# A change to a kernel

A Trainium2 kernel in Tile for eight cores. Each change is traced through the code before it is run; then its result is given, and at the end why.

## The inputs

From the reference program:

~~~python
kernel_name = 'mk_adj_preln_d2_adj_r2_c30c23'
~~~

The reference program's inputs, by name, type and shape, before any split over the cores:

~~~text
x: bfloat16 [8, 1024, 128]
adj: bfloat16 [1024, 1024]
L0_gnn_W: bfloat16 [128, 128]
L0_gnn_b_lin: bfloat16 [128]
L0_gnn_b: bfloat16 [128]
L1_gnn_Wc: bfloat16 [128, 128]
L1_gnn_bc: bfloat16 [128]
L1_gnn_g1: bfloat16 [128]
L1_gnn_be1: bfloat16 [128]
L1_gnn_Wq: bfloat16 [128, 128]
L1_gnn_Wk: bfloat16 [128, 128]
L1_gnn_Wv: bfloat16 [128, 128]
L1_gnn_Wo: bfloat16 [128, 128]
L1_gnn_bo: bfloat16 [128]
L1_gnn_g2: bfloat16 [128]
L1_gnn_be2: bfloat16 [128]
L1_gnn_W1: bfloat16 [128, 256]
L1_gnn_b1: bfloat16 [256]
L1_gnn_W2: bfloat16 [256, 128]
L1_gnn_b2: bfloat16 [128]
L1_gnn_g3: bfloat16 [128]
L1_gnn_be3: bfloat16 [128]
~~~

## The kernel

This version passes the check below. Parts that the changes do not touch are left out, as marked.

~~~python
from concourse import bass, mybir
from concourse.masks import make_identity
from concourse.libnrt import ArmIdentity
from concourse.replica_groups import get_dma_mask_from_physical
BF = mybir.dt.bfloat16
F32 = mybir.dt.float32
I32 = mybir.dt.int32
AF = mybir.ActivationFunctionType
ALU = mybir.AluOpType
P = 128
NT = 8
N = 1024
D = 128
H = 4
EPS = 1e-5
L0_SHIFT = 50.0
CHEB_STEPS = 4
RHO = 0.6
WARM = 11
LAG = 6
REP = 32
POOL_MASKS = (16, 18, 20, 23, 25, 27)
CHUNKS = ((0, 4), (4, 2), (6, 2))
def input_shard_spec():
    return {"x": (("core_a", "core_b", "hbm"), None, None)}
def kernel(tc, ins, outs):
    nc = tc.nc
    out = outs[0]
    with (
        tc.tile_pool(name="const", bufs=1) as cp,
        tc.tile_pool(name="work", bufs=2) as wp,
        tc.tile_pool(name="prob", bufs=8) as pp,
        tc.tile_pool(name="small", bufs=4) as sp,
        tc.tile_pool(name="psS", bufs=2, space=bass.MemoryType.PSUM) as psS,
        tc.tile_pool(name="psB", bufs=3, space=bass.MemoryType.PSUM) as psB,
        tc.tile_pool(name="psE", bufs=1, space=bass.MemoryType.PSUM) as psE,
    ):
        def S_ps(dt=F32):
            return psS.tile([P, 1024], dt, name="ps_s", tag="s")
        def S_1(shape, dt=F32):
            return S_ps(dt)[:, 0 : shape[1]]
        def B_ps(shape=(P, 512), dt=F32):
            return psB.tile(list(shape), dt, name="ps_b", tag="b")
        def E_ps(shape=(P, 512), dt=F32):
            return psE.tile(list(shape), dt, name="ps_e", tag="e")
        def const(name, shape, dt=BF):
            return cp.tile(list(shape), dt, name=name)
        x_sb = const("x_sb", [P, NT, D])
        for c, (t0, nb) in enumerate(CHUNKS):
            eng = nc.scalar if c == 0 else nc.sync
            eng.dma_start(out=x_sb[:, t0 : t0 + nb], in_=ins["x"][0, t0 * P : (t0 + nb) * P].rearrange("(p t) d -> p t d", t=nb))
        nc.scalar.preload_act_table_set("natural_log_exp_and_others")
        ident = const("ident", [P, P])
        make_identity(nc, ident[:])
        ones = const("ones", [P, P])
        nc.vector.memset(ones[:], 1.0)
        wide = const("wide", [P, 512])
        nc.vector.memset(wide[:], 0.0)
        ps = E_ps()
        for _ in range(WARM):
            nc.tensor.matmul(ps[:], lhsT=ones[:], rhs=wide[:], start=True, stop=True)
        def keep_warm(ps, n):
            for _ in range(n):
                nc.tensor.matmul(ps[:, 0:512], lhsT=ones[:], rhs=wide[:], start=True, stop=True)
        W0 = const("W0", [P, D])
        nc.sync.dma_start(out=W0[:], in_=ins["L0_gnn_W"][:, :])
        def col(name, key):
            n = ins[key].shape[0] // P
            raw = const(name + "_raw", [P, n])
            nc.sync.dma_start(out=raw[:], in_=ins[key][:].rearrange("(t p) -> p t", p=P))
            t = const(name, [P, n], F32)
            nc.gpsimd.tensor_copy(out=t[:], in_=raw[:])
            return t
        def row(name, key):
            t = const(name, [P, D])
            nc.sync.dma_start(out=t[:], in_=ins[key][:].partition_broadcast(P))
            return t
        A = const("A", [P, NT, N])
# ... lines 79 to 84 left out
        wts = {}
# ... lines 86 to 89 left out
        g1c = col("g1c", "L1_gnn_g1")
        be1c = col("be1c", "L1_gnn_be1")
        bo_c = col("bo_c", "L1_gnn_bo")
        g2c = col("g2c", "L1_gnn_g2")
        be2c = col("be2c", "L1_gnn_be2")
        W1 = const("W1", [P, 256])
        nc.sync.dma_start(out=W1[:], in_=ins["L1_gnn_W1"][:, :])
        W2 = const("W2", [P, 2, D])
        nc.sync.dma_start(out=W2[:], in_=ins["L1_gnn_W2"][:, :].rearrange("(t p) d -> p t d", p=P))
        b1c = col("b1c", "L1_gnn_b1")
        b2c = col("b2c", "L1_gnn_b2")
        g3_r = row("g3_r", "L1_gnn_g3")
        be3_r = row("be3_r", "L1_gnn_be3")
        onesf = const("onesf", [P, P], F32)
# ... lines 104 to 110 left out
        def rsqrt_newton(r, var, nt, between=()):
            def t(name, dt=F32):
                return sp.tile([P, nt], dt, name=name, tag=f"{name}{nt}")
# ... lines 114 to 130 left out
        def ln(dst, src, nt, rstd="act", sides=None):
            st = sp.tile([P, nt, 6], F32, name="st", tag=f"st{nt}")
            mv = sp.tile([P, nt, 2], F32, name="mv", tag=f"mv{nt}")
            for t in range(nt):
                nc.vector.bn_stats(out=st[:, t], in_=src(t))
            for t in range(nt):
                nc.vector.bn_aggr(out=mv[:, t], in_=st[:, t])
            r = sp.tile([P, nt], F32, name="r", tag=f"r{nt}")
            if rstd == "act":
                lv = sp.tile([P, nt], F32, name="lv", tag=f"lv{nt}")
                nc.scalar.activation(out=lv[:], in_=mv[:, :, 1], func=AF.Ln, bias=eps_t[:])
                nc.scalar.activation(out=r[:], in_=lv[:], func=AF.Exp, scale=-0.5)
            elif rstd == "newton":
                rsqrt_newton(r, mv[:, :, 1], nt)
            else:
                ve = sp.tile([P, nt], F32, name="ve", tag=f"ve{nt}")
                nc.vector.tensor_scalar(out=ve[:], in0=mv[:, :, 1], scalar1=EPS, scalar2=None, op0=ALU.add)
                nc.gpsimd.tensor_tensor(out=r[:], in0=ve[:], in1=mhalf[:, 0:nt], op=ALU.pow)
            sides = sides or (nc.vector,) * nt
            if nc.scalar in sides:
                nmr = sp.tile([P, nt], F32, name="nmr", tag=f"nmr{nt}")
                nc.vector.scalar_tensor_tensor(out=nmr[:], in0=mv[:, :, 0], scalar=-1.0, in1=r[:], op0=ALU.mult, op1=ALU.mult)
            for t in range(nt):
                if sides[t] is nc.scalar:
                    nc.scalar.activation(out=dst(t), in_=src(t), func=AF.Identity, scale=r[:, t : t + 1], bias=nmr[:, t : t + 1])
                else:
                    sides[t].tensor_scalar(out=dst(t), in0=src(t), scalar1=mv[:, t, 0:1], scalar2=r[:, t : t + 1],
                                           op0=ALU.subtract, op1=ALU.mult)
        def transposes(src, nt):
            ps = S_ps(BF)
            for t in range(nt):
                nc.tensor.transpose(ps[:, t * P : (t + 1) * P], src(t), ident[:])
            return ps[:, 0 : nt * P]
        def relu_to_cols(dst, ps, t0, nb, eng):
            o = dst[:, t0 * P : (t0 + nb) * P].rearrange("d (p t) -> d t p", t=nb)
            i = ps.rearrange("d (t p) -> d t p", t=nb)
            if eng is nc.scalar:
                nc.scalar.activation(out=o, in_=i, func=AF.Relu)
            else:
                nc.vector.tensor_scalar(out=o, in0=i, scalar1=0.0, scalar2=None, op0=ALU.max)
        sched = tc.manual_schedule(engines={mybir.EngineType.PE})
        sched.__enter__()
        xz = const("xz", [P, NT, D])
        xrT = const("xrT", [P, N])
        hT = [const(f"hT{k}", [P, 512]) for k in range(2)]
        V0 = const("V0", [P, NT, 129])
        nc.gpsimd.memset(V0[:, :, 128:129], 1.0)
        AT = const("AT", [P, NT, N])
        S = const("S", [P, NT, N])
        e = const("e", [P, NT])
        E = const("E", [P, NT, P])
        En = const("En", [P, NT, P])
        cs = const("cs", [P, 2], F32)
        mu4 = const("four_mu", [P, 1], F32)
        xb = const("xb", [P, NT, D], F32)
        y = const("y", [P, NT, D], F32)
        def transpose_A(t):
            ps = B_ps((P, N), BF)
            for j in range(NT):
                nc.tensor.transpose(ps[:, j * P : (j + 1) * P], A[:, t, j * P : (j + 1) * P], ident[:])
            src = ps[:].rearrange("p (j i) -> p j i", j=NT)
            dst = AT[:, :, t * P : (t + 1) * P]
            if t in (1, 4):
                nc.scalar.activation(out=dst, in_=src, func=AF.Copy)
            else:
                nc.vector.tensor_copy(out=dst, in_=src)
        def column_sums(t):
            for j in range(NT):
                nc.tensor.matmul(dps[:, 1, j], lhsT=A[:, t, j * P : (j + 1) * P], rhs=ones[:, 0:REP],
                                 start=(t == 0 and j == 0), stop=(t == NT - 1), skip_group_check=True)
        def row_sums(t):
            for j in range(NT):
                nc.tensor.matmul(dps[:, 0, t], lhsT=AT[:, j, t * P : (t + 1) * P], rhs=ones[:, 0:REP],
                                 start=False, stop=(j == NT - 1), skip_group_check=True)
        pes = []
        def l0_scores(m):
            ps = S_ps()
            for hf in range(2):
                nc.tensor.matmul(ps[:, hf * 512 : hf * 512 + 512], lhsT=hT[m // 4][:, (m % 4) * P : (m % 4 + 1) * P],
                                 rhs=hT[hf][:], start=True, stop=True)
            pe = pp.tile([P, N], BF, name="pe", tag="pe")
            nc.scalar.activation(out=pe[:], in_=ps[:], func=AF.Exp, bias=sh_t[:])
            pes.append(pe)
        def colsum(V, w):
            ps = B_ps((P, w))
            for t in range(NT):
                nc.tensor.matmul(ps[:], lhsT=ones[:], rhs=V(t), start=(t == 0), stop=(t == NT - 1))
            return ps
        for t0 in (0, 4):
            ln(lambda t: xz[:, t0 + t], lambda t: x_sb[:, t0 + t], 4,
               sides=(nc.vector, nc.vector, nc.gpsimd, nc.scalar) if t0 == 0 else (nc.vector, nc.gpsimd, nc.vector, nc.scalar))
        dps = E_ps((P, 2, NT, REP))
        def take_A(t):
            transpose_A(t)
            column_sums(t)
        take_A(0)
        take_A(1)
        for k, (t0, nb) in enumerate(CHUNKS):
# ... lines 229 to 232 left out
        ps = S_ps()
        for hf in range(2):
# ... lines 235 to 244 left out
        for hf in range(2):
# ... lines 246 to 257 left out
        ps = colsum(lambda t: V0[:, t], 129)
# ... lines 259 to 262 left out
        def matvec(v, M):
            ps = E_ps((P, NT, REP))
            for j in range(NT):
                for i in range(NT):
                    nc.tensor.matmul(ps[:, i], lhsT=M[:, j, i * P : (i + 1) * P], rhs=v[:, j : j + 1].broadcast_to([P, REP]),
                                     start=(j == 0 and i == 0), stop=(j == NT - 1), skip_group_check=True)
                if j == 3:
                    yield
            return ps[:, :, 0]
        def eig():
            with tc.high_priority():
                dsb = sp.tile([P, 2, NT], F32, name="dsb", tag="dsb")
                nc.vector.tensor_copy(out=dsb[:], in_=dps[:, :, :, 0])
                ub = sp.tile([P, NT], BF, name="ub", tag="ub")
                nc.vector.tensor_tensor(out=ub[:], in0=dsb[:, 0], in1=dsb[:, 1], op=ALU.add)
                nc.vector.tensor_scalar(out=e[:], in0=dsb[:, 0], scalar1=0.0, scalar2=None, op0=ALU.is_equal)
            yield
            with tc.high_priority():
                tot = E_ps((P, NT))
                nc.tensor.matmul(tot[:], lhsT=ones[:], rhs=ub[:], start=True, stop=True)
                tr = sp.tile([P, 1], F32, name="tr", tag="tr")
                nc.vector.tensor_reduce(out=tr[:], in_=tot[:], axis=mybir.AxisListType.X, op=ALU.add)
                nc.vector.tensor_scalar(out=tr[:], in0=tr[:], scalar1=RHO / N, scalar2=1e-6, op0=ALU.mult, op1=ALU.max)
                nc.vector.reciprocal(out=cs[:, 0:1], in_=tr[:])
                nc.vector.tensor_scalar(out=cs[:, 1:2], in0=cs[:, 0:1], scalar1=2.0, scalar2=None, op0=ALU.mult)
                v_prev = ones[:, 0:NT]
                v_cur = sp.tile([P, NT], BF, name="vk", tag="vk")
                nc.vector.tensor_scalar(out=v_cur[:], in0=ub[:], scalar1=cs[:, 0:1], scalar2=None, op0=ALU.mult)
            yield
            for k in range(CHEB_STEPS):
                with tc.high_priority():
                    u = yield from matvec(v_cur, S)
                    if k < CHEB_STEPS - 1:
                        v_new = sp.tile([P, NT], BF, name="vk", tag="vk")
                        nc.vector.scalar_tensor_tensor(out=v_new[:], in0=u, scalar=cs[:, 1:2], in1=v_prev, op0=ALU.mult, op1=ALU.subtract)
                        v_prev, v_cur = v_cur[:], v_new
                yield
            with tc.high_priority():
                pr = sp.tile([P, 3, NT], F32, name="pr", tag="pr")
                us = sp.tile([P, NT], F32, name="us", tag="us")
                nc.vector.tensor_copy(out=us[:], in_=u)
                nc.vector.tensor_tensor(out=pr[:, 0], in0=v_cur[:], in1=v_cur[:], op=ALU.mult)
                nc.vector.tensor_tensor(out=pr[:, 1], in0=us[:], in1=v_cur[:], op=ALU.mult)
                nc.vector.tensor_tensor(out=pr[:, 2], in0=us[:], in1=us[:], op=ALU.mult)
                dots = E_ps((P, 3 * NT))
                nc.tensor.matmul(dots[:], lhsT=onesf[:], rhs=pr[:].rearrange("p a b -> p (a b)"), start=True, stop=True)
                dd = const("dd", [P, 3], F32)
                nc.vector.tensor_reduce(out=dd[:], in_=dots[:].rearrange("p (a b) -> p a b", a=3), axis=mybir.AxisListType.X, op=ALU.add)
                mu = const("mu", [P, 2], F32)
                nc.vector.reciprocal(out=mu[:, 0:1], in_=dd[:, 0:1])
                nc.vector.tensor_scalar(out=mu[:, 0:1], in0=mu[:, 0:1], scalar1=dd[:, 1:2], scalar2=2e-8, op0=ALU.mult, op1=ALU.add)
                nc.vector.reciprocal(out=mu[:, 1:2], in_=mu[:, 0:1])
                nc.vector.tensor_scalar(out=mu4[:], in0=mu[:, 1:2], scalar1=4.0, scalar2=None, op0=ALU.mult)
        eg = eig()
        step = lambda: next(eg, None)
        step()
        l0_scores(4)
        step()
        l0_scores(5)
        def nat(t):
            t0, nb = next((a, b) for a, b in CHUNKS if a <= t < a + b)
            return bass.ds(t0 * P + t - t0, P, step=nb)
        av = [B_ps((P, 3 * 129)) for _ in range(3)]
        def av_slice(i):
            return av[i // 3][:, (i % 3) * 129 : (i % 3) * 129 + 129]
        def l0_mask(m):
            pm = pp.tile([P, N], BF, name="pm", tag="pm", bufs=4)
            nc.vector.tensor_tensor(out=pm[:], in0=pes[m][:], in1=AT[:, m], op=ALU.mult)
            return pm
        def l0_av(m, pm):
            for i in range(NT):
                nc.tensor.matmul(av_slice(i), lhsT=pm[:, nat(i)], rhs=V0[:, m],
                                 start=(m == 0 and i % 3 == 0), stop=False, skip_group_check=True)
        def add_S(t, eng):
            eng.tensor_tensor(out=S[:, t], in0=A[:, t], in1=AT[:, t], op=ALU.add)
        add_S(6, nc.gpsimd)
        add_S(7, nc.gpsimd)
        nc.gpsimd.tensor_tensor(out=E[:], in0=ident[:].unsqueeze(1).broadcast_to([P, NT, P]),
                                in1=e[:].unsqueeze(2).broadcast_to([P, NT, P]), op=ALU.mult)
        for t0, nb in CHUNKS:
            nc.gpsimd.tensor_copy(out=En[:, t0 : t0 + nb].rearrange("q t p -> q (t p)").rearrange("q (t p) -> q t p", t=nb),
                                  in_=E[:, t0 : t0 + nb].rearrange("q t p -> q (t p)").rearrange("q (p t) -> q t p", t=nb))
        add_S(0, nc.vector)
# ... lines 346 to 354 left out
        for m in range(NT):
            l0_av(m, pms[m])
            if m + 2 < NT:
                pms.append(l0_mask(m + 2))
            if m in (3, 4):
                step()
        for i in range(NT):
            nc.tensor.matmul(av_slice(i), lhsT=En[:, i], rhs=vs0[:], start=False, stop=True, skip_group_check=True)
        step()
        rs = const("rs", [P, NT], F32)
        yz = const("yz", [P, NT, D])
        hxT = const("hxT", [P, N])
        G = const("G", [P, NT, D])
        Gb = const("Gb", [P, NT, D])
        for k in range(3):
            n = min(3, NT - 3 * k)
            nc.vector.reciprocal(out=rs[:, 3 * k : 3 * k + n],
                                 in_=av[k][:, 0 : n * 129].rearrange("p (t d) -> p t d", d=129)[:, :, 128])
        def y_ln(t0):
            for i in range(t0, t0 + 4):
                nc.vector.scalar_tensor_tensor(out=y[:, i], in0=av_slice(i)[:, 0:128], scalar=rs[:, i : i + 1], in1=xb[:, i],
                                               op0=ALU.mult, op1=ALU.add)
            ln(lambda t: yz[:, t0 + t], lambda t: y[:, t0 + t], 4, sides=(nc.scalar, nc.vector, nc.vector, nc.scalar))
        def y_cols(c):
            t0, nb = CHUNKS[c]
            if c == 0:
                ps = transposes(lambda t: yz[:, t0 + t], nb)
            else:
                ps = B_ps((P, nb * P), BF)
                for t in range(nb):
                    nc.tensor.transpose(ps[:, t * P : (t + 1) * P], yz[:, t0 + t], ident[:])
                ps = ps[:]
            relu_to_cols(hxT, ps, t0, nb, nc.scalar if c != 2 else nc.vector)
        def g_half(hf):
            h4 = slice(hf * 4, hf * 4 + 4)
            ps = S_ps()
            for t in range(4):
                nc.tensor.matmul(ps[:, t * P : (t + 1) * P], lhsT=hxT[:, (hf * 4 + t) * P : (hf * 4 + t + 1) * P], rhs=wts["Wc"][:], start=True, stop=True)
            src = ps[:, 0:512].rearrange("p (t d) -> p t d", t=4)
            if hf == 0:
                nc.scalar.activation(out=G[:, h4], in_=src, func=AF.Copy)
            else:
                nc.vector.tensor_copy(out=G[:, h4], in_=src)
            nc.gpsimd.tensor_tensor(out=Gb[:, h4], in0=G[:, h4], in1=bc_r[:].unsqueeze(1).broadcast_to([P, 4, D]), op=ALU.subtract)
        y_ln(0)
        step()
        step()
        step()
        y_ln(4)
        y_cols(0)
        step()
        g_half(0)
        warm = S_ps()
        keep_warm(warm, 4)
        y_cols(1)
        y_cols(2)
        step()
        keep_warm(warm, 2)
        g_half(1)
        keep_warm(warm, 2)
        for _ in eg:
            pass
        x1T = [const(f"x1T{k}", [P, 512]) for k in range(2)]
        x1b = [const(f"x1b{k}", [P, 512]) for k in range(2)]
        qT = [const(f"qT{k}", [P, 512]) for k in range(2)]
        kT = [const(f"kT{k}", [P, 512]) for k in range(2)]
        V = [const(f"V{k}", [P, 4, H, 33]) for k in range(2)]
        for k in range(2):
            nc.gpsimd.memset(V[k][:, :, :, 32:33], 1.0)
        vsum = const("vsum", [P, H * 33])
        vs_ps = []
        def x1_pre(hf):
            U = B_ps()
            for i in range(4):
                for t in range(NT):
                    nc.tensor.matmul(U[:, i * P : (i + 1) * P], lhsT=AT[:, t, (hf * 4 + i) * P : (hf * 4 + i + 1) * P], rhs=G[:, t],
                                     start=(t == 0), stop=(t == NT - 1))
            h = wp.tile([P, 4, D], F32, name="h", tag="h")
            nc.vector.scalar_tensor_tensor(out=h[:].rearrange("p t d -> p (t d)"), in0=U[:], scalar=mu4[:],
                                           in1=Gb[:, hf * 4 : hf * 4 + 4].rearrange("p t d -> p (t d)"), op0=ALU.mult, op1=ALU.subtract)
            z = wp.tile([P, 4, D], BF, name="z", tag="z")
            ln(lambda t: z[:, t], lambda t: h[:, t], 4, sides=(nc.vector, nc.scalar, nc.vector, nc.scalar) if hf == 0 else (nc.vector, nc.vector, nc.vector, nc.gpsimd))
            return z
        def x1_t(hf, z):
            sl = slice(hf * 512, hf * 512 + 512)
            zt = E_ps((P, 512), BF)
            for t in range(4):
                nc.tensor.transpose(zt[:, t * P : (t + 1) * P], z[:, t], ident[:])
            hr = wp.tile([P, 512], BF, name="hr", tag="hr")
            nc.scalar.activation(out=hr[:], in_=zt[:], func=AF.Relu, scale=g1c[:], bias=be1c[:])
            nc.vector.tensor_tensor(out=x1T[hf][:], in0=hr[:], in1=hxT[:, sl], op=ALU.add)
            nc.gpsimd.tensor_scalar(out=x1b[hf][:], in0=x1T[hf][:], scalar1=bo_c[:], scalar2=None, op0=ALU.add)
        def x1_qk(hf):
            ps = B_ps()
            nc.tensor.matmul(ps[:], lhsT=wts["Wk"][:], rhs=x1T[hf][:], start=True, stop=True)
            nc.scalar.activation(out=kT[hf][:], in_=ps[:], func=AF.Copy)
            ps = E_ps()
            nc.tensor.matmul(ps[:], lhsT=wts["Wq"][:], rhs=x1T[hf][:], start=True, stop=True)
            nc.vector.tensor_copy(out=qT[hf][:], in_=ps[:])
        def x1_v(hf):
            ps = B_ps()
            for t in range(4):
                nc.tensor.matmul(ps[:, t * P : (t + 1) * P], lhsT=x1T[hf][:, t * P : (t + 1) * P], rhs=wts["Wv"][:], start=True, stop=True)
            nc.vector.tensor_copy(out=V[hf][:, :, :, 0:32], in_=ps[:].rearrange("p (t h d) -> p t h d", t=4, h=H))
        scale = 1.0 / (32.0 ** 0.5)
        yb = const("yb", [P, NT, D], F32)
        every = [const(f"every{c}", [P, 8, nb * D]) for c, (_, nb) in enumerate(CHUNKS)]
        fin = [const(f"fin{c}", [P, nb * D]) for c, (_, nb) in enumerate(CHUNKS)]
        accs = {}
        groups = [(c, m0, g) for c, (t0, nb) in enumerate(CHUNKS) for m0 in range(0, NT, 4 // nb) for g in range(2)]
        def cols(tiles, t0, nb):
            return tiles[t0 // 4][:, (t0 % 4) * P : (t0 % 4 + nb) * P]
        def scores(i):
            c, m0, g = groups[i]
            t0, nb = CHUNKS[c]
            w, mg = nb * P, 4 // nb
            ps = S_ps()
            for k in range(mg):
                m = m0 + k
                for h in (2 * g, 2 * g + 1):
                    o = (h % 2) * 512 + k * w
                    nc.tensor.matmul(ps[:, o : o + w], lhsT=kT[m // 4][32 * h : 32 * h + 32, (m % 4) * P : (m % 4 + 1) * P],
                                     rhs=cols(qT, t0, nb)[32 * h : 32 * h + 32], start=True, stop=True)
            pe = pp.tile([P, 1024], BF, name="pe", tag="pe")
            nc.scalar.activation(out=pe[:], in_=ps[:], func=AF.Exp, scale=scale)
            pm = pp.tile([P, 2, mg, w], BF, name="pm1", tag="pm1", bufs=9)
            eng = nc.gpsimd if i in POOL_MASKS else nc.vector
            with tc.high_priority():
                eng.tensor_tensor(out=pm[:], in0=pe[:].rearrange("p (h k n) -> p h k n", h=2, k=mg),
                                  in1=AT[:, m0 : m0 + mg, t0 * P : t0 * P + w].unsqueeze(1).broadcast_to([P, 2, mg, w]), op=ALU.mult)
            return pm
        def weigh(i, pm):
            c, m0, g = groups[i]
            t0, nb = CHUNKS[c]
            mg = 4 // nb
            if m0 == 0 and g == 0:
                accs[c] = [B_ps((P, 2, H, 33)) for _ in range(nb // 2)]
            acc = accs[c]
            for k in range(mg):
                for h in (2 * g, 2 * g + 1):
                    for b in range(nb):
                        nc.tensor.matmul(acc[b // 2][:, b % 2, h], lhsT=pm[:, h % 2, k, b * P : (b + 1) * P], rhs=V[(m0 + k) // 4][:, (m0 + k) % 4, h],
                                         start=(m0 + k + g + h == 0 and b % 2 == 0), stop=False, skip_group_check=True)
            if m0 + mg == NT and g == 1:
# ... lines 499 to 503 left out
        def ffn_in(c):
# ... lines 505 to 507 left out
            on = wp.tile([P, nb, H, 32], BF, name="on", tag=f"on{nb}")
            for k, a in enumerate(acc):
                rec = sp.tile([P, 2, H], F32, name="rec", tag="rec")
# ... lines 511 to 518 left out
            onT = wp.tile([P, w], BF, name="onT", tag=f"onT{nb}")
# ... lines 520 to 526 left out
                nc.tensor.matmul(ps[:, t * P : (t + 1) * P], lhsT=onT[:, t * P : (t + 1) * P], rhs=wts["Wo"][:], start=False, stop=True,
                                 skip_group_check=True)
            z = wp.tile([P, nb, D], BF, name="z2", tag=f"z2{nb}")
            if c < 1:
                ln(lambda t: z[:, t], lambda t: ps[:, t * P : (t + 1) * P], nb)
            else:
                st = sp.tile([P, nb, 6], F32, name="st", tag=f"st{nb}")
                mv = sp.tile([P, nb, 2], F32, name="mv", tag=f"mv{nb}")
# ... lines 535 to 538 left out
                ve = sp.tile([P, nb], F32, name="ve", tag=f"ve{nb}")
                nc.vector.tensor_scalar(out=ve[:], in0=mv[:, :, 1], scalar1=EPS, scalar2=None, op0=ALU.add)
                r = sp.tile([P, nb], F32, name="r", tag=f"r{nb}")
# ... lines 542 to 555 left out
        st3, r3, nm3, z3s = {}, {}, {}, {}
        def up_mm(c):
            w = CHUNKS[c][1] * P
            up[c] = ps = S_ps() if c == 0 else B_ps()
            for j in range(2):
                nc.tensor.matmul(ps[:, j * w : j * w + w], lhsT=W1[:, j * P : (j + 1) * P], rhs=x2T[c][:], start=True, stop=True)
        def gelu(c):
            w = CHUNKS[c][1] * P
            for j in range(2):
                nc.scalar.activation(out=gls[c][:, j], in_=up[c][:, j * w : j * w + w], func=AF.Gelu, bias=b1c[:, j : j + 1])
        def down_pre(c, alloc):
            nb = CHUNKS[c][1]
            down[c] = ps = alloc((P, nb * P))
            for t in range(nb):
                nc.tensor.matmul(ps[:, t * P : (t + 1) * P], lhsT=x2b[c][:, bass.ds(t, P, step=nb)], rhs=ident[:], start=(t == 0), stop=False,
                                 skip_group_check=True)
        def down_mm(c):
            nb = CHUNKS[c][1]
            for j in range(2):
                for t in range(nb):
                    nc.tensor.matmul(down[c][:, t * P : (t + 1) * P], lhsT=gls[c][:, j, bass.ds(t, P, step=nb)], rhs=W2[:, j],
                                     start=False, stop=(j == 1), skip_group_check=True)
        def ln3_stats(c):
            nb = CHUNKS[c][1]
            st = sp.tile([P, nb, 6], F32, name="st", tag=f"st{nb}")
            mv = sp.tile([P, nb, 2], F32, name="mv", tag=f"mv3{c}", bufs=1)
            for t in range(nb):
                nc.vector.bn_stats(out=st[:, t], in_=down[c][:, t * P : (t + 1) * P])
            for t in range(nb):
                nc.vector.bn_aggr(out=mv[:, t], in_=st[:, t])
            st3[c] = mv
        def ln3_rstd(c, between=()):
            nb = CHUNKS[c][1]
            r3[c] = r = sp.tile([P, nb], F32, name="r", tag=f"r3{c}", bufs=1)
            if c == 2:
                rsqrt_newton(r, st3[c][:, :, 1], nb, between)
            else:
                ve = sp.tile([P, nb], F32, name="ve", tag=f"ve{nb}")
                nc.vector.tensor_scalar(out=ve[:], in0=st3[c][:, :, 1], scalar1=EPS, scalar2=None, op0=ALU.add)
                nc.gpsimd.tensor_tensor(out=r[:], in0=ve[:], in1=mhalf[:, 0:nb], op=ALU.pow)
        def ln3_shift(c):
            nb = CHUNKS[c][1]
            nm3[c] = sp.tile([P, nb], F32, name="nmr", tag=f"nmr3{c}", bufs=1)
            nc.vector.scalar_tensor_tensor(out=nm3[c][:], in0=st3[c][:, :, 0], scalar=-1.0, in1=r3[c][:], op0=ALU.mult, op1=ALU.mult)
        def ln3_apply(c):
            nb = CHUNKS[c][1]
            z3s[c] = z3 = wp.tile([P, nb, D], BF, name="z3", tag=f"z3{c}", bufs=1)
            for t in range(nb):
                src = down[c][:, t * P : (t + 1) * P]
                if c != 1:
                    nc.vector.tensor_scalar(out=z3[:, t], in0=src, scalar1=st3[c][:, t, 0:1], scalar2=r3[c][:, t : t + 1],
                                            op0=ALU.subtract, op1=ALU.mult)
                else:
                    nc.scalar.activation(out=z3[:, t], in_=src, func=AF.Identity, scale=r3[c][:, t : t + 1], bias=nm3[c][:, t : t + 1])
        zgs = {}
        def scale_out(c):
            t0, nb = CHUNKS[c]
            zgs[c] = zg = wp.tile([P, nb, D], BF, name="zg", tag=f"zg{c}", bufs=1)
            nc.vector.tensor_tensor(out=zg[:], in0=z3s[c][:], in1=g3_r[:].unsqueeze(1).broadcast_to([P, nb, D]), op=ALU.mult)
        def add_residual(c):
            t0, nb = CHUNKS[c]
            nc.vector.tensor_tensor(out=fin[c][:].rearrange("p (t d) -> p t d", t=nb), in0=zgs[c][:], in1=yb[:, t0 : t0 + nb], op=ALU.add)
        z0 = x1_pre(0)
        z1 = x1_pre(1)
        x1_t(0, z0)
        x1_qk(0)
        pms = {}
        queue = []
        def advance():
            for item in list(queue):
                item[1] -= 1
                if item[1] <= 0:
                    item[1] = next(item[0], None)
                    if item[1] is None:
                        queue.remove(item)
        nc.gpsimd.tensor_tensor(out=yb[:], in0=y[:], in1=be3_r[:].unsqueeze(1).broadcast_to([P, NT, D]), op=ALU.add)
        n = len(groups)
        for i in range(n + LAG):
            if i == n:
                sched.__exit__(None, None, None)
                sched = tc.manual_schedule(engines={mybir.EngineType.PE, mybir.EngineType.Activation, mybir.EngineType.DVE, mybir.EngineType.Pool})
                sched.__enter__()
            if i < n:
                if i == 2:
                    x1_t(1, z1)
                    x1_v(0)
                if i == 5:
                    x1_qk(1)
                if i == 6:
                    x1_v(1)
                if i == 8:
                    ps = E_ps((P, H * 33))
                    for t in range(NT):
                        nc.tensor.matmul(ps[:], lhsT=ones[:], rhs=V[t // 4][:, t % 4].rearrange("p h d -> p (h d)"), start=(t == 0), stop=(t == NT - 1))
                    nc.vector.tensor_copy(out=vsum[:], in_=ps[:])
                pms[i] = scores(i)
            if i >= LAG:
                k = i - LAG
                weigh(k, pms.pop(k))
                c, m0, g = groups[k]
# ... lines 656 to 662 left out
        last = ffn_in(2)
        next(tail1)
        next(last)
        next(tail1)
        for _ in tail0:
            pass
        up_mm(0)
        gelu(0)
        next(last)
        next(tail1)
        next(last)
        down_pre(0, S_1)
        next(tail1)
        next(last)
        down_mm(0)
        for _ in tail1:
            pass
        for _ in last:
# ... lines 681 to 723 left out
~~~

## The check

Each version is built for the chip and then run in the instruction-level simulator with its race detector on. The run must end, and the outputs must be finite and agree with the reference within bounds. A version can fail by a data race, a semaphore race, a deadlock, NaN or inf, wrong values, a read of memory that it has not written, or a refusal by the build. The simulator fills memory that was never written with NaN and refuses most reads of bytes that still belong to an earlier tile. Tile gives a tile its slot at its first write; tiles of one tag take their slots in the order in which the code first writes them, while other ready work may be reordered; a deadlock over slots is found when the kernel is built.

## Change 1, to the kernel above

~~~diff
--- before.py
+++ after.py
@@ -19,6 +19,10 @@
 WARM = 11
 LAG = 6
 REP = 32
+SUM_LO, SUM_HI = 1e-30, 1e30
+EIG_TOL = 2e-4
+NORM2_MAX = 424.0
+SAFE_STEPS = 2048
 POOL_MASKS = (16, 18, 20, 23, 25, 27)
 CHUNKS = ((0, 4), (4, 2), (6, 2))
 def input_shard_spec():
@@ -182,6 +186,13 @@
         En = const("En", [P, NT, P])
         cs = const("cs", [P, 2], F32)
         mu4 = const("four_mu", [P, 1], F32)
+        dd = const("dd", [P, 3], F32)
+        mu = const("mu", [P, 2], F32)
+        bad = const("bad", [P, 1], I32)
+        blk = const("blk", [P, H])
+        nc.gpsimd.memset(blk[:], 0.0)
+        for h in range(H):
+            nc.gpsimd.memset(blk[32 * h : 32 * h + 32, h : h + 1], 1.0)
         xb = const("xb", [P, NT, D], F32)
         y = const("y", [P, NT, D], F32)
         def transpose_A(t):
@@ -306,9 +317,7 @@
                 nc.vector.tensor_tensor(out=pr[:, 2], in0=us[:], in1=us[:], op=ALU.mult)
                 dots = E_ps((P, 3 * NT))
                 nc.tensor.matmul(dots[:], lhsT=onesf[:], rhs=pr[:].rearrange("p a b -> p (a b)"), start=True, stop=True)
-                dd = const("dd", [P, 3], F32)
                 nc.vector.tensor_reduce(out=dd[:], in_=dots[:].rearrange("p (a b) -> p a b", a=3), axis=mybir.AxisListType.X, op=ALU.add)
-                mu = const("mu", [P, 2], F32)
                 nc.vector.reciprocal(out=mu[:, 0:1], in_=dd[:, 0:1])
                 nc.vector.tensor_scalar(out=mu[:, 0:1], in0=mu[:, 0:1], scalar1=dd[:, 1:2], scalar2=2e-8, op0=ALU.mult, op1=ALU.add)
                 nc.vector.reciprocal(out=mu[:, 1:2], in_=mu[:, 0:1])
@@ -362,6 +371,7 @@
             nc.tensor.matmul(av_slice(i), lhsT=En[:, i], rhs=vs0[:], start=False, stop=True, skip_group_check=True)
         step()
         rs = const("rs", [P, NT], F32)
+        okay = const("okay", [P, 2 * NT + 2 + 2 * NT * H])
         yz = const("yz", [P, NT, D])
         hxT = const("hxT", [P, N])
         G = const("G", [P, NT, D])
@@ -396,6 +406,33 @@
             else:
                 nc.vector.tensor_copy(out=G[:, h4], in_=src)
             nc.gpsimd.tensor_tensor(out=Gb[:, h4], in0=G[:, h4], in1=bc_r[:].unsqueeze(1).broadcast_to([P, 4, D]), op=ALU.subtract)
+        def check(dst, src, limit, op):
+            nc.gpsimd.tensor_scalar(out=dst, in0=src, scalar1=limit, scalar2=None, op0=op)
+        def check_l0():
+            check(okay[:, 0:NT], rs[:], SUM_LO, ALU.is_ge)
+            check(okay[:, NT : 2 * NT], rs[:], SUM_HI, ALU.is_le)
+            uv = sp.tile([P, 2], F32, name="uv", tag="uv")
+            nc.gpsimd.tensor_tensor(out=uv[:, 0:1], in0=dd[:, 2:3], in1=dd[:, 0:1], op=ALU.mult)
+            nc.gpsimd.tensor_tensor(out=uv[:, 1:2], in0=dd[:, 1:2], in1=dd[:, 1:2], op=ALU.mult)
+            nc.gpsimd.tensor_scalar(out=uv[:, 1:2], in0=uv[:, 1:2], scalar1=1.0 + EIG_TOL, scalar2=None, op0=ALU.mult)
+            nc.gpsimd.tensor_tensor(out=uv[:, 0:1], in0=uv[:, 1:2], in1=uv[:, 0:1], op=ALU.subtract)
+            check(okay[:, 2 * NT : 2 * NT + 1], uv[:, 0:1], 0.0, ALU.is_ge)
+            check(okay[:, 2 * NT + 1 : 2 * NT + 2], mu[:, 0:1], 0.0, ALU.is_ge)
+        def norms():
+            ps = E_ps((P, 2, NT, H))
+            for a in range(2):
+                for t in range(NT):
+                    nc.tensor.matmul(ps[:, a, t], lhsT=sqs[a][t // 4][:, (t % 4) * P : (t % 4 + 1) * P], rhs=blk[:],
+                                     start=(a == 0 and t == 0), stop=True, skip_group_check=True)
+            nc.vector.tensor_scalar(out=okay[:, 2 * NT + 2 :], in0=ps[:].rearrange("p a t h -> p (a t h)"), scalar1=NORM2_MAX, scalar2=None,
+                                    op0=ALU.is_le)
+            okm = sp.tile([P, 1], BF, name="okm", tag="okm")
+            nc.vector.tensor_reduce(out=okm[:], in_=okay[:], axis=mybir.AxisListType.X, op=ALU.min)
+            return okm
+        def unsafe(okm):
+            ps = E_ps((P, 1))
+            nc.tensor.matmul(ps[:], lhsT=ones[:], rhs=okm[:], start=True, stop=True)
+            nc.vector.tensor_scalar(out=bad[:], in0=ps[:], scalar1=P - 0.5, scalar2=None, op0=ALU.is_lt)
         y_ln(0)
         step()
         step()
@@ -418,11 +455,15 @@
         x1b = [const(f"x1b{k}", [P, 512]) for k in range(2)]
         qT = [const(f"qT{k}", [P, 512]) for k in range(2)]
         kT = [const(f"kT{k}", [P, 512]) for k in range(2)]
-        V = [const(f"V{k}", [P, 4, H, 33]) for k in range(2)]
+        V = [const(f"Vh{k}", [P, 4, H, 33]) for k in range(2)]
         for k in range(2):
             nc.gpsimd.memset(V[k][:, :, :, 32:33], 1.0)
         vsum = const("vsum", [P, H * 33])
-        vs_ps = []
+        sqs = [[const(f"sq{a}{k}", [P, 512]) for k in range(2)] for a in range(2)]
+        def squares():
+            for a, src in enumerate((qT, kT)):
+                for k in range(2):
+                    nc.gpsimd.tensor_tensor(out=sqs[a][k][:], in0=src[k][:], in1=src[k][:], op=ALU.mult)
         def x1_pre(hf):
             U = B_ps()
             for i in range(4):
@@ -457,7 +498,9 @@
                 nc.tensor.matmul(ps[:, t * P : (t + 1) * P], lhsT=x1T[hf][:, t * P : (t + 1) * P], rhs=wts["Wv"][:], start=True, stop=True)
             nc.vector.tensor_copy(out=V[hf][:, :, :, 0:32], in_=ps[:].rearrange("p (t h d) -> p t h d", t=4, h=H))
         scale = 1.0 / (32.0 ** 0.5)
-        yb = const("yb", [P, NT, D], F32)
+        yb = const("yb", [P, 2, NT, D], F32)
+        nc.gpsimd.memset(yb[:, 1], 0.0)
+        zg = [const(f"zg{c}", [P, 2, nb, D]) for c, (_, nb) in enumerate(CHUNKS)]
         every = [const(f"every{c}", [P, 8, nb * D]) for c, (_, nb) in enumerate(CHUNKS)]
         fin = [const(f"fin{c}", [P, nb * D]) for c, (_, nb) in enumerate(CHUNKS)]
         accs = {}
@@ -607,14 +650,13 @@
                                             op0=ALU.subtract, op1=ALU.mult)
                 else:
                     nc.scalar.activation(out=z3[:, t], in_=src, func=AF.Identity, scale=r3[c][:, t : t + 1], bias=nm3[c][:, t : t + 1])
-        zgs = {}
         def scale_out(c):
             t0, nb = CHUNKS[c]
-            zgs[c] = zg = wp.tile([P, nb, D], BF, name="zg", tag=f"zg{c}", bufs=1)
-            nc.vector.tensor_tensor(out=zg[:], in0=z3s[c][:], in1=g3_r[:].unsqueeze(1).broadcast_to([P, nb, D]), op=ALU.mult)
+            nc.vector.tensor_tensor(out=zg[c][:, 0], in0=z3s[c][:], in1=g3_r[:].unsqueeze(1).broadcast_to([P, nb, D]), op=ALU.mult)
         def add_residual(c):
             t0, nb = CHUNKS[c]
-            nc.vector.tensor_tensor(out=fin[c][:].rearrange("p (t d) -> p t d", t=nb), in0=zgs[c][:], in1=yb[:, t0 : t0 + nb], op=ALU.add)
+            nc.vector.tensor_tensor(out=fin[c][:].rearrange("p (t d) -> p t d", t=nb), in0=zg[c][:, bass.ds(is_bad, 1)].squeeze(1),
+                                    in1=yb[:, bass.ds(is_bad, 1), t0 : t0 + nb].squeeze(1), op=ALU.add)
         z0 = x1_pre(0)
         z1 = x1_pre(1)
         x1_t(0, z0)
@@ -628,11 +670,159 @@
                     item[1] = next(item[0], None)
                     if item[1] is None:
                         queue.remove(item)
-        nc.gpsimd.tensor_tensor(out=yb[:], in0=y[:], in1=be3_r[:].unsqueeze(1).broadcast_to([P, NT, D]), op=ALU.add)
+        nc.gpsimd.tensor_tensor(out=yb[:, 0], in0=y[:], in1=be3_r[:].unsqueeze(1).broadcast_to([P, NT, D]), op=ALU.add)
+        def safe():
+            def scratch(a, b, dt=BF):
+                v = S[:, a:b].rearrange("p a b -> p (a b)")
+                return v.bitcast(F32) if dt is F32 else v
+            def small(name, shape, dt=F32):
+                return cp.tile(list(shape), dt, name="safe_" + name)
+            def natural(tiles, t):
+                t0, nb = next((a, b) for a, b in CHUNKS if a <= t < a + b)
+                return tiles[t0 // 4][:, bass.ds((t0 % 4) * P + t - t0, P, step=nb)]
+            def graph_rows(t):
+                t0, nb = next((a, b) for a, b in CHUNKS if a <= t < a + b)
+                g = pp.tile([P, N], BF, name="g", tag="pm1", bufs=9)
+                nc.sync.dma_start(out=g[:], in_=ins["adj"][t0 * P : (t0 + nb) * P, :].rearrange("(p t) n -> p t n", t=nb)[:, t - t0])
+                return g
+            v, w, f, c, tot = small("v", [P, NT], BF), small("w", [P, NT]), small("f", [P, 1]), small("c", [P, 1]), small("tot", [P, NT])
+            def apply_S(v):
+                ps = S_ps()[:, 0 : NT * 2].rearrange("p (t k) -> p t k", k=2)
+                for j in range(NT):
+                    for i in range(NT):
+                        nc.tensor.matmul(ps[:, i], lhsT=S[:, j, i * P : (i + 1) * P], rhs=v[:, j : j + 1].broadcast_to([P, 2]),
+                                         start=(j == 0 and i == 0), stop=(j == NT - 1), skip_group_check=True)
+                return ps[:, :, 0]
+            nc.vector.memset(v[:], 1.0)
+            nc.vector.tensor_copy(out=w[:], in_=apply_S(v))
+            ps = S_ps()[:, 0:NT]
+            nc.tensor.matmul(ps, lhsT=onesf[:], rhs=w[:], start=True, stop=True)
+            nc.vector.tensor_reduce(out=c[:], in_=ps, axis=mybir.AxisListType.X, op=ALU.add)
+            nc.vector.tensor_scalar(out=c[:], in0=c[:], scalar1=1.0 / N, scalar2=1e-6, op0=ALU.mult, op1=ALU.max)
+            with tc.For_i(0, SAFE_STEPS):
+                nc.vector.scalar_tensor_tensor(out=w[:], in0=v[:], scalar=c[:], in1=apply_S(v), op0=ALU.mult, op1=ALU.add)
+                ps = S_ps()[:, 0:NT]
+                nc.tensor.matmul(ps, lhsT=onesf[:], rhs=w[:], start=True, stop=True)
+                nc.vector.tensor_reduce(out=f[:], in_=ps, axis=mybir.AxisListType.X, op=ALU.add)
+                nc.vector.reciprocal(out=f[:], in_=f[:])
+                nc.vector.tensor_scalar(out=v[:], in0=w[:], scalar1=f[:], scalar2=float(N), op0=ALU.mult, op1=ALU.mult)
+            pr = small("pr", [P, 2, NT])
+            nc.vector.tensor_copy(out=tot[:], in_=apply_S(v))
+            nc.vector.tensor_tensor(out=pr[:, 0], in0=v[:], in1=v[:], op=ALU.mult)
+            nc.vector.tensor_tensor(out=pr[:, 1], in0=tot[:], in1=v[:], op=ALU.mult)
+            ps = S_ps()[:, 0 : 2 * NT]
+            nc.tensor.matmul(ps, lhsT=onesf[:], rhs=pr[:].rearrange("p a b -> p (a b)"), start=True, stop=True)
+            dots = small("dots", [P, 2])
+            nc.vector.tensor_reduce(out=dots[:], in_=ps.rearrange("p (a b) -> p a b", a=2), axis=mybir.AxisListType.X, op=ALU.add)
+            nc.vector.reciprocal(out=dots[:, 0:1], in_=dots[:, 0:1])
+            nc.vector.tensor_scalar(out=dots[:, 0:1], in0=dots[:, 0:1], scalar1=dots[:, 1:2], scalar2=2e-8, op0=ALU.mult, op1=ALU.add)
+            nc.vector.reciprocal(out=dots[:, 0:1], in_=dots[:, 0:1])
+            nc.vector.tensor_scalar(out=mu4[:], in0=dots[:, 0:1], scalar1=4.0, scalar2=None, op0=ALU.mult)
+            sc, tm = scratch(0, 2, F32), scratch(2, 4, F32)
+            mx, sm = small("mx", [P, 1]), small("sm", [P, 1])
+            def soft():
+                nc.vector.tensor_reduce(out=mx[:], in_=sc, axis=mybir.AxisListType.X, op=ALU.max)
+                nc.vector.tensor_scalar(out=mx[:], in0=mx[:], scalar1=-1.0, scalar2=None, op0=ALU.mult)
+                pe = pp.tile([P, N], BF, name="pe", tag="pe")
+                nc.scalar.activation(out=pe[:], in_=sc, func=AF.Exp, bias=mx[:])
+                nc.vector.tensor_reduce(out=sm[:], in_=pe[:], axis=mybir.AxisListType.X, op=ALU.add)
+                nc.vector.reciprocal(out=sm[:], in_=sm[:])
+                ps = transposes(lambda j: pe[:, j * P : (j + 1) * P], NT)
+                pt = pp.tile([P, N], BF, name="pt", tag="pm", bufs=4)
+                nc.vector.tensor_copy(out=pt[:], in_=ps)
+                return pt
+            def average(pt, V, w):
+                ps = S_ps()[:, 0:w]
+                for j in range(NT):
+                    nc.tensor.matmul(ps, lhsT=pt[:, j * P : (j + 1) * P], rhs=V(j), start=(j == 0), stop=(j == NT - 1))
+                return ps
+            for t in range(NT):
+                g = graph_rows(t)
+                ps = S_ps()
+                for hf in range(2):
+                    nc.tensor.matmul(ps[:, hf * 512 : hf * 512 + 512], lhsT=natural(hT, t), rhs=hT[hf][:], start=True, stop=True)
+                nc.vector.tensor_tensor(out=sc, in0=ps[:], in1=g[:], op=ALU.mult)
+                nc.vector.tensor_scalar(out=tm, in0=sc, scalar1=0.0, scalar2=-1e16, op0=ALU.is_equal, op1=ALU.mult)
+                nc.vector.tensor_tensor(out=sc, in0=sc, in1=tm, op=ALU.add)
+                av = average(soft(), lambda j: V0[:, j, 0:128], D)
+                nc.vector.scalar_tensor_tensor(out=y[:, t], in0=av, scalar=sm[:], in1=xb[:, t], op0=ALU.mult, op1=ALU.add)
+            def norm(dst, src):
+                ln(lambda t: dst[:, t], src, dst.shape[1], rstd="pow")
+            for c0 in (0, 4):
+                norm(yz[:, c0 : c0 + 4], lambda t: y[:, c0 + t])
+            for t0, nb in CHUNKS:
+                relu_to_cols(hxT, transposes(lambda t: yz[:, t0 + t], nb), t0, nb, nc.vector)
+            for hf in range(2):
+                g_half(hf)
+            for hf in range(2):
+                U = S_ps()
+                for i in range(4):
+                    for t in range(NT):
+                        nc.tensor.matmul(U[:, i * P : (i + 1) * P], lhsT=AT[:, t, (hf * 4 + i) * P : (hf * 4 + i + 1) * P], rhs=G[:, t],
+                                         start=(t == 0), stop=(t == NT - 1))
+                h = wp.tile([P, 4, D], F32, name="h", tag="h")
+                nc.vector.scalar_tensor_tensor(out=h[:].rearrange("p t d -> p (t d)"), in0=U[:, 0:512], scalar=mu4[:],
+                                               in1=Gb[:, hf * 4 : hf * 4 + 4].rearrange("p t d -> p (t d)"), op0=ALU.mult, op1=ALU.subtract)
+                z = wp.tile([P, 4, D], BF, name="z", tag="z")
+                norm(z, lambda t: h[:, t])
+                zt = transposes(lambda t: z[:, t], 4)
+                hr = wp.tile([P, 512], BF, name="hr", tag="hr")
+                nc.scalar.activation(out=hr[:], in_=zt, func=AF.Relu, scale=g1c[:], bias=be1c[:])
+                nc.vector.tensor_tensor(out=x1T[hf][:], in0=hr[:], in1=hxT[:, hf * 512 : hf * 512 + 512], op=ALU.add)
+                for dst, wt in ((qT, "Wq"), (kT, "Wk")):
+                    ps = S_ps()[:, 0:512]
+                    nc.tensor.matmul(ps, lhsT=wts[wt][:], rhs=x1T[hf][:], start=True, stop=True)
+                    nc.vector.tensor_copy(out=dst[hf][:], in_=ps)
+                ps = S_ps()[:, 0:512]
+                for t in range(4):
+                    nc.tensor.matmul(ps[:, t * P : (t + 1) * P], lhsT=x1T[hf][:, t * P : (t + 1) * P], rhs=wts["Wv"][:], start=True, stop=True)
+                nc.vector.tensor_copy(out=xz[:, hf * 4 : hf * 4 + 4], in_=ps.rearrange("p (t d) -> p t d", t=4))
+                nc.vector.tensor_scalar(out=x1T[hf][:], in0=x1T[hf][:], scalar1=bo_c[:], scalar2=None, op0=ALU.add)
+            on = small("on", [P, H, 32], BF)
+            onT, xT, xbT = small("onT", [P, P], BF), small("xT", [P, P], BF), small("xbT", [P, P], BF)
+            z = small("z", [P, 1, D], BF)
+            gl = small("gl", [P, 2, P], BF)
+            zf = small("zf", [P, D])
+            for t in range(NT):
+                g = graph_rows(t)
+                for h in range(H):
+                    ps = S_ps()
+                    for hf in range(2):
+                        nc.tensor.matmul(ps[:, hf * 512 : hf * 512 + 512], lhsT=natural(qT, t)[32 * h : 32 * h + 32],
+                                         rhs=kT[hf][32 * h : 32 * h + 32], start=True, stop=True)
+                    nc.vector.scalar_tensor_tensor(out=sc, in0=ps[:], scalar=scale, in1=g[:], op0=ALU.mult, op1=ALU.mult)
+                    nc.vector.tensor_scalar(out=tm, in0=g[:], scalar1=1e9, scalar2=-1e9, op0=ALU.mult, op1=ALU.add)
+                    nc.vector.tensor_tensor(out=sc, in0=sc, in1=tm, op=ALU.add)
+                    av = average(soft(), lambda j: xz[:, j, 32 * h : 32 * h + 32], 32)
+                    nc.vector.tensor_scalar(out=on[:, h], in0=av, scalar1=sm[:], scalar2=None, op0=ALU.mult)
+                nc.vector.tensor_copy(out=onT[:], in_=transposes(lambda _: on[:].rearrange("p h d -> p (h d)"), 1))
+                ps = S_ps()[:, 0:P]
+                nc.tensor.matmul(ps, lhsT=natural(x1T, t), rhs=ident[:], start=True, stop=False)
+                nc.tensor.matmul(ps, lhsT=onT[:], rhs=wts["Wo"][:], start=False, stop=True)
+                norm(z, lambda _: ps)
+                nc.vector.tensor_scalar(out=xT[:], in0=transposes(lambda _: z[:, 0], 1), scalar1=g2c[:], scalar2=be2c[:], op0=ALU.mult, op1=ALU.add)
+                nc.vector.tensor_scalar(out=xbT[:], in0=xT[:], scalar1=b2c[:], scalar2=None, op0=ALU.add)
+                ps = S_ps()[:, 0 : 2 * P]
+                for j in range(2):
+                    nc.tensor.matmul(ps[:, j * P : (j + 1) * P], lhsT=W1[:, j * P : (j + 1) * P], rhs=xT[:], start=True, stop=True)
+                for j in range(2):
+                    nc.scalar.activation(out=gl[:, j], in_=ps[:, j * P : (j + 1) * P], func=AF.Gelu, bias=b1c[:, j : j + 1])
+                ps = S_ps()[:, 0:P]
+                nc.tensor.matmul(ps, lhsT=xbT[:], rhs=ident[:], start=True, stop=False)
+                for j in range(2):
+                    nc.tensor.matmul(ps, lhsT=gl[:, j], rhs=W2[:, j], start=False, stop=(j == 1))
+                norm(z, lambda _: ps)
+                nc.vector.tensor_tensor(out=zf[:], in0=z[:, 0], in1=g3_r[:], op=ALU.mult)
+                nc.vector.tensor_tensor(out=zf[:], in0=zf[:], in1=be3_r[:], op=ALU.add)
+                c, (t0, nb) = next((c, k) for c, k in enumerate(CHUNKS) if k[0] <= t < sum(k))
+                nc.vector.tensor_tensor(out=zg[c][:, 1, t - t0], in0=zf[:], in1=y[:, t], op=ALU.add)
         n = len(groups)
         for i in range(n + LAG):
             if i == n:
                 sched.__exit__(None, None, None)
+                is_bad = nc.values_load(bad[0:1, 0:1], min_val=0, max_val=1)
+                with tc.If(is_bad > 0, preferred_fallthrough_block=False):
+                    safe()
                 sched = tc.manual_schedule(engines={mybir.EngineType.PE, mybir.EngineType.Activation, mybir.EngineType.DVE, mybir.EngineType.Pool})
                 sched.__enter__()
             if i < n:
@@ -643,6 +833,13 @@
                     x1_qk(1)
                 if i == 6:
                     x1_v(1)
+                if i == 7:
+                    check_l0()
+                    squares()
+                if i == 14:
+                    okm = norms()
+                if i == 17:
+                    unsafe(okm)
                 if i == 8:
                     ps = E_ps((P, H * 33))
                     for t in range(NT):
~~~

### Trace

1. The hunks in order.
 - Five constants.
 - `dd`, `mu`, `bad` [P,1] I32 and `blk` [P,4] become early const tiles. `blk` is filled on Pool.
 - The inner `dd` and `mu` allocations go.
 - `okay` [P, 2*8+2+64 = 82].
 - `check_l0` (Pool; tag `uv`), `norms` (an `e` bank; `okm`) and `unsafe` (an `e` bank; `bad`).
 - V tiles renamed `Vh0`, `Vh1`; `vs_ps` dropped; `sqs` (4 x 1 KiB) and `squares` on Pool.
 - `yb` gains a second plane, zeroed; `zg` moves from wp to const with two planes.
 - `scale_out` and `add_residual` use plane 0 or plane `is_bad`.
 - `safe()`: tags `s`, `pe`, `pm`, `pm1`, `h`, `z`, `hr`, those that `ln` takes from the small pool, plus `safe_` constants.
 - At i==n: `values_load` and `tc.If`. Calls are added at i = 7, 14 and 17.

2. Early tiles. Does anyone read `dd` or `mu` before it is written? `eig` writes `dd` by `tensor_reduce(out=dd[:]...)` and `mu[:,0:1]`, then `mu[:,1:2]`. `for _ in eg: pass` exhausts that generator before the group loop, and `check_l0` is called at i==7. Both names now resolve to the kernel-scope tiles. `blk` is zeroed, then ones go to partitions 0-31 col 0 through 96-127 col 3. The starts 0, 32, 64 and 96 lie within 128, and all bytes are written.

3. `check_l0`. `rs` is [P,8], filled by three reciprocals (3+3+2). `okay[:,0:8]` and `[:,8:16]` take the limits, 16 takes the eigenvalue test and 17 takes `mu>=0`. Pool reads only SBUF here, so the Trainium skill's rule that GpSimd cannot touch PSUM holds. `uv[:,0:1]` = dd2*dd0. `uv[:,1:2]` = dd1², then times 1.0002. The last subtraction leaves dd1²(1+tol) - dd2*dd0 in column 0. Both columns exist before they are read.

4. `squares` and `norms`. `qT` and `kT` half 0 come from `x1_qk(0)` before the loop, and half 1 from `x1_qk(1)` at i==5. `squares` follows at i==7, so all four sources exist. In `norms`, `ps[:, a, t]` is 4 columns of 64 fp32 = 256 bytes, one bank. `start` is true only at a=0,t=0, clearing the bank's bits. The 15 later products write different columns with clear bits, hence overwrite. For a=1,t=7, `sqs[1][1][:, 384:512]` is in range. Each lhsT is 128x128 bf16 and rhs is 128x4, giving 128x4. DVE writes `okay[:, 18:82]`, so all 82 columns are written before the min reduction.

5. Is `e`, with its single slot, a cycle? Users in order are `x1_t(1)` at i=2, `x1_qk(1)` at i=5, `vsum` at i=8, `norms` at i=14 and `unsafe` at i=17. Each earlier tile is read out by ScalarE or DVE with no later PE instruction needed. PE waits at i=14 for `sqs`, made by Pool from tiles written by i=5, before the Pool masks that start at 16. No edge points backwards. Where ffn_in takes its banks is left out; its first call follows weigh(15) at i=21, after `unsafe`.

6. `unsafe`. ones(128x128) times `okm` counts good partitions, 128 when all pass. 128 < 127.5 is 0, otherwise 1. 0, 1 and 128 are exact in bf16 or fp32. Does the bf16 output of `tensor_reduce(... op=ALU.min)` trip a low-precision check? Min adds nothing and selects 0 or 1, so no accumulation error exists; a builder that checks by dtype alone stays a small risk.

7. Rename. `V0` [P,8,129] and the old `const("V0")` from `f"V{k}"` shared a name, hence a tag and its one slot. `safe` reads `V0[:, j, 0:128]` late, after `V[0]` is written. With `Vh0` the two are separate, so the late read finds the layer-0 data. Other const names (`zg0`, `sq00`, `safe_*`) collide with no printed name.

8. `zg` and `yb`. Plane 0 of `yb` is written by Pool's add and plane 1 by memset. `zg[c][:,0]` is written by `scale_out`; `zg[c][:,1]` only in `safe`. Does `add_residual` read unwritten bytes? `bass.ds(is_bad,1)` picks plane 0 when `bad` is 0, and plane 1 only when the branch that fills all t=0..7 has run. When `is_bad` is 1, fin = plane 1 + 0. Plane 1 already holds z*g3+be3+y, so nothing is added twice. Main-path values in plane 0 are ignored then.
 `is_bad` is bound at i==32; the residual comes after down_mm, later. The squeezed shapes are [P,nb,D] against `fin` seen as [P,nb,D].

9. Register load. `bad[0:1,0:1]` is I32, written by DVE at i==17, and the load stands after `sched.__exit__` at i==32. Tile orders traced accesses. The range is 0..1, as the comparison gives.

10. Slots across the If. groups: 16+8+8 = 32. At i==32, masks 26..31 are unweighed, so six of nine `pm1` slots are live. `graph_rows` asks for `pm1` sixteen times with one live at a time. Is that a deadlock, since the matmuls that read 26..31 are traced only after the If? Slots come from a free pool: three are free, and each `g` is released inside the block after its last read, but that alone does not show that the If can start. The matmuls that read 26..31 touch nothing that `safe` writes, so Tile may schedule them ahead of the If; likely no deadlock. `pe` (8) has no live tile after its masks; `pm` (4) is idle since layer 0. `accs` hold `b` banks, which `safe` does not use.

11. `s` has two slots. In `safe` each `ps` is read out before the next product needs its values: scores to `sc`, transposes to `pt`, average to `on`, and so on. In code order one is live at a time. Whether ffn_in holds `s` tiles over the If is left out. The printed later allocations, `up_mm(0)` and `down_pre(0, S_1)`, come after it. The `z`, `h` and `hr` tiles of layer 1 are consumed by i=2.

12. `safe` inside. `apply_S`: `ps` [P,8,2], start only at (0,0), others overwrite then accumulate over j. `sc` = S[:,0:2] as fp32 is 2048*2 bytes = 1024 fp32; `tm` takes S[:,2:4]; both are used after the last `apply_S`. The fp32 products pair `onesf` with fp32 `w` and `pr`. `natural` steps by 4 or 2 and stays within 512: t=7 gives start 2*128+2*128+1 = 513?
 
13. Correction to 12: for t=7 the chunk is (6,2), t0%4 = 2, so the start is 256+1 = 257, step 2, 128 elements, last 511. In range. For t=3: start 3, last 3+508 = 511. In range.
 The local name `c` is first the scale tile and later an index; the tile's last use is in the loop above. `h` likewise is a tile first and an index later. `norm(z, lambda _: ps)` runs at once, before `ps` is rebound.

14. Is the branch taken on the drawn inputs? `rs` is 1/sum of exp(score-50), far from 1e±30 for normalised rows. bf16 rounding of `v_cur` gives a relative spread near 1e-6, under 2e-4 unless Chebyshev has not converged. The q and k norms against 424 cannot be computed here. If taken, `safe` computes the same function with 2048 trips, so the main hazard is run length.

15. Space. Growth is mainly `zg` about 2 KiB net, `yb` 4 KiB, `sqs` 4 KiB, `Vh0` about 1 KiB, and `safe_` about 3 KiB. Printed large tiles come to about 190 KiB of the roughly 208 usable, ffn tiles being partly left out. By that rough count about 18 KiB remain for the tiles not counted.

16. Weighing. No certain fault was found. The riskiest access is `zg[c][:, bass.ds(is_bad, 1)]`, closed by `scale_out` writing plane 0 and `safe` writing plane 1 under the same flag. Remaining doubt lies in the slots over the If and the conditional's build. The forecast is a pass.

Verdict before the run: it passes the check (chance of passing: 68 in 100).

### Result

The version passed the check.

## Why change 1 passed

A near version deadlocked:

~~~text
concourse.bass_interp.DeadlockException: Deadlock detected!
Tile V0_1074 (needed by I-1076, InstMemset from kernel.py::460) is waiting for a slot of tag 'V0' (without tag= or offset=, a tile's tag is its name) of pool 'const' (bufs=1); all of that tag's slots are held by V0_222.
If the tiles on a line above must be live at the same time, raise bufs= for their tag or give some of them another tag.
Core 0, ins I-1307, InstMatmult from kernel.py::539 deadlocked waiting for instruction I-1076, InstMemset from kernel.py::460 to complete in instruction I-1307
[cut]
~~~

From that version to this one:

~~~diff
--- before.py
+++ after.py
@@ -456,5 +456,5 @@
         qT = [const(f"qT{k}", [P, 512]) for k in range(2)]
         kT = [const(f"kT{k}", [P, 512]) for k in range(2)]
-        V = [const(f"V{k}", [P, 4, H, 33]) for k in range(2)]
+        V = [const(f"Vh{k}", [P, 4, H, 33]) for k in range(2)]
         for k in range(2):
             nc.gpsimd.memset(V[k][:, :, :, 32:33], 1.0)
~~~

The pass holds because the layer-1 value tiles no longer share a tag with the layer-0 tile `V0`. The change adds a late reader of that tile: `safe()`, traced at i == 32, uses `lambda j: V0[:, j, 0:128]`. With `const(f"V{k}", ...)`, k = 0 gives a second tile named `V0`. By the message, a tile without `tag=` takes its name as tag, and `const` has one slot.

The near version shows the result. `V0_1074`, needed by the memset I-1076, waits for the slot held by `V0_222`; the matmul I-1307 waits for I-1076. Counted from the hunk headers, line 539 is the product in `weigh`, whose `rhs=V[(m0 + k) // 4]...` reads the new tiles. The cycle closes because `V0_222` is released only after the reads in `safe()`, which follow the group loop's matmuls, and those need the new tile.

The kernel before the change had the same two names. There the last printed reads of layer 0's `V0`, in `l0_av`, come before the second tile's memset, so the slot came free in time. `f"Vh{k}"` gives the new tiles their own slots. The deciding rule, one slot per tag with the name as default tag, comes from the message.

On a chip. No chip run of this version is shown, and a pass in the simulator leaves that open.

The trace in hindsight. Step 7 decided it: it names the shared tag, its one slot, the late read in `safe` and the rename. It leaves unsaid that the old name would stop the build in a deadlock.

Step 12's "513?" is false: the start is 257 and the last element 511, as step 13 corrects. Step 16's "The riskiest access is `zg[c][:, bass.ds(is_bad, 1)]`" is neither borne out nor refuted: the near run broke on the `V0` name, which the new tiles of this version no longer share.

Steps 5, 8, 11 and 15 rested partly on left-out lines. Step 14's spread "near 1e-6" is a guess.

The pass settles that the version builds with its slots, its space and the `tc.If`, and that bf16 `min` is accepted. Whether the branch ran is not shown.

To carry over. When a change adds a late read of a tile from a one-slot pool, check whether another tile of the same generated name is first written before that read, since the name is the default tag and the earlier tile then keeps the slot.
